# Store schedule on the sync queue and the bias-and-residual loop on the Vector engine rewritten in terms of batches

A Trainium2 kernel in raw Bass, reviewed for correctness before it was run.

## The reference

~~~python
import numpy as np
import jax
import jax.numpy as jnp
def _softmax(x, axis=-1):
    return jax.nn.softmax(x, axis=axis)
def _gelu(x):
    return jax.nn.gelu(x, approximate=True)
def _silu(x):
    return jax.nn.silu(x)
def _sigmoid(x):
    return jax.nn.sigmoid(x)
def _layernorm(x, axis=-1, eps=1e-05):
    m = jnp.mean(x, axis=axis, keepdims=True)
    v = jnp.var(x, axis=axis, keepdims=True)
    return (x - m) / jnp.sqrt(v + eps)
def _scatter_add(tgt, idx, src, axis=0):
    return tgt.at[idx].add(src)
def _segment_sum(src, seg, n):
    return jax.ops.segment_sum(src, seg, n)
kernel_name = 'mk_cond_resid_d1_seqx_r4_5819cd'
def setup_inputs(seed: int=0):
    np.random.seed(seed)
    _w = jnp.asarray
    def _rec_inputs():
        import jax
        import jax.numpy as jnp
        _rk = jax.random.key(seed)
        x = -0.0003929 + 0.9999 * jax.random.normal(jax.random.fold_in(_rk, 1), (16, 256, 256), jnp.float32)
        _lenS = 256 - jax.random.randint(jax.random.fold_in(_rk, 7), (16,), 0, max(1, 256 // 4) + 1, jnp.int32)
        _lenS2 = 256 - jax.random.randint(jax.random.fold_in(_rk, 8), (16,), 0, max(1, 256 // 4) + 1, jnp.int32)
        itok_B_0_63 = jax.random.randint(jax.random.fold_in(_rk, 11), (16,), 0, 64, jnp.int32)
        return (x, itok_B_0_63)
    x, itok_B_0_63 = _rec_inputs()
    def _L0_cond_setup():
        import jax, jax.numpy as jnp
        import numpy as np
        NUM_CATEGORIES = 64
        INPUT_DIM = 256
        HIDDEN_DIM = 256
        B = 64
        S = 64
        key = jax.random.key(seed)
        kx, kc, kw = jax.random.split(key, 3)
        x = jax.random.normal(kx, (B, S, INPUT_DIM), dtype=jnp.float32)
        cat_ids = jax.random.randint(kc, (B,), 0, NUM_CATEGORIES, dtype=jnp.int32)
        W = 0.02 * jax.random.normal(kw, (NUM_CATEGORIES, INPUT_DIM, HIDDEN_DIM), dtype=jnp.float32)
        b = jnp.zeros((NUM_CATEGORIES, HIDDEN_DIM), dtype=jnp.float32)
        return {'x': x, 'cat_ids': cat_ids, 'W': W, 'b': b}
    _L0_cond_all = _L0_cond_setup()
    _L0_cond_in = {k: v for k, v in _L0_cond_all.items() if k in ('W', 'b')}
    del _L0_cond_all
    return {'x': x, 'itok_B_0_63': itok_B_0_63, 'L0_cond_W': _L0_cond_in['W'], 'L0_cond_b': _L0_cond_in['b']}
def reference(x, itok_B_0_63, L0_cond_W, L0_cond_b):
    import jax
    import jax.numpy as jnp
    def _L0_cond_ref(x, cat_ids, W, b):
        import jax, jax.numpy as jnp
        import numpy as np
        NUM_CATEGORIES = 64
        INPUT_DIM = 256
        HIDDEN_DIM = 256
        B = 64
        S = 64
        selected_W = W[cat_ids]
        selected_b = b[cat_ids]
        out = jnp.einsum('bsd,bdh->bsh', x, selected_W) + selected_b[:, None, :]
        return out
    x = x + _L0_cond_ref(x, itok_B_0_63, L0_cond_W, L0_cond_b)
    return x
_drawn_inputs = setup_inputs
def setup_inputs(seed=0):
    import zlib
    import numpy as np
    out = dict(_drawn_inputs(seed))
    spreads = {'L0_cond_b': (0.0, 0.1)}
    factors = {}
    for name, (base, spread) in spreads.items():
        noise = np.random.default_rng([zlib.crc32(name.encode()), seed]).standard_normal(out[name].shape)
        drawn = base * np.exp(spread * noise) if base else spread * noise
        out[name] = jnp.asarray(drawn.astype(out[name].dtype))
    for name, factor in factors.items():
        out[name] = (out[name] * factor).astype(out[name].dtype)
    return out
~~~

## The kernel before

This version passed the check below.

~~~python
from contextlib import ExitStack
import concourse.bass as bass
from concourse import mybir
P = 128
PSUM_BANKS = 8
BANK_COLUMNS = 512
WARM_UP_MATMULS = 10
STORE_BATCHES = 2
def conditional_residual_kernel(nc, x_t, ids, weights, biases, out_t):
    F32 = mybir.dt.float32
    BF16 = mybir.dt.bfloat16
    ALU = mybir.AluOpType
    _, batches, halves, seq = x_t.shape
    categories, dim, hidden = weights.shape
    assert dim == hidden == halves * P and seq <= BANK_COLUMNS
    x_groups = [(0, 1), (1, 2)] + [(b, b + 2) for b in range(2, batches, 2)]
    group_of = {b: g for g, (first, end) in enumerate(x_groups) for b in range(first, end)}
    out_groups = [(b, b + 2) for b in range(0, batches - 2, 2)]
    last_batch = batches - 1
    w_rows = weights.rearrange("c (p k) h -> c p (k h)", k=halves)
    with ExitStack() as ctx:
        def sb(name, shape, dt):
            return ctx.enter_context(nc.sbuf_tensor(name, shape, dt))
        def sem(name):
            return ctx.enter_context(nc.semaphore(name))
        x_sb = sb("x_sb", [P, batches, halves, seq], F32)
        w_sb = sb("w_sb", [P, batches, halves * hidden], F32)
        out_sb = sb("out_sb", [P, batches, halves, seq], F32)
        bias_rows = sb("bias_rows", [categories, hidden], F32)
        bias_t = sb("bias_t", [P, halves, categories], F32)
        identity = sb("identity", [categories, categories], F32)
        zeros = sb("zeros", [P, BANK_COLUMNS], BF16)
        acc = ctx.enter_context(nc.psum_tensor("acc", [P, PSUM_BANKS, BANK_COLUMNS], F32))
        borrowed_unit = PSUM_BANKS - 1
        warm_up_ps = acc[:, borrowed_unit, :]
        bias_ps = acc[:, borrowed_unit, 0:halves * categories].rearrange("p (m c) -> p m c", m=halves)
        x_landed = [sem(f"x_landed{g}") for g in range(len(x_groups))]
        w_landed = [sem(f"w_landed{b}") for b in range(batches)]
        bias_rows_landed = sem("bias_rows_landed")
        zeros_ready = sem("zeros_ready")
        identity_zeroed = sem("identity_zeroed")
        identity_ready = sem("identity_ready")
        bias_transposed = sem("bias_transposed")
        bias_ready = sem("bias_ready")
        product_ready = sem("product_ready")
        sum_ready = sem("sum_ready")
        out_stored = sem("out_stored")
        def load_categories(engine, first, count):
            _, values = nc.values_load_multi_w_load_instructions(
                ids[0:1, bass.ds(first, count)], engines=[engine.engine], min_val=0, max_val=categories - 1,
                skip_runtime_bounds_check_because="an id is a category number, so 0 <= id < categories")
            return list(values)
        def load_x(engine, g):
            first, end = x_groups[g]
            engine.dma_start(x_sb[:, first:end], x_t[:, first:end]).then_inc(x_landed[g], 16)
        block = ctx.enter_context(nc.Block())
        @block.sync
        def _(sp):
            load_x(sp, 0)
            load_x(sp, 1)
            sp.dma_start(bias_rows[:, :], biases).then_inc(bias_rows_landed, 16)
            with sp.Fori(0, len(out_groups)) as i:
                first = i * STORE_BATCHES
                sp.wait_ge(sum_ready, halves * STORE_BATCHES * (i + 1))
                sp.dma_start(out_t[:, bass.ds(first, STORE_BATCHES)],
                             out_sb[:, bass.ds(first, STORE_BATCHES)]).then_inc(out_stored, 16)
            first=14
            sp.wait_ge(sum_ready, halves * (first+1))
            sp.dma_start(out_t[:, first:first+1], out_sb[:, first:first+1]).then_inc(out_stored, 16)
            for m in range(halves):
                sp.wait_ge(sum_ready, halves * last_batch + m + 1)
                sp.dma_start(out_t[:, last_batch, m], out_sb[:, last_batch, m]).then_inc(out_stored, 16)
            sp.wait_ge(out_stored, 16 * (len(out_groups) + halves+1))
        @block.scalar
        def _(act):
            def load_w(b, category):
                act.dma_start(w_sb[:, b, :], w_rows[bass.ds(category, 1), :, :].rearrange("c p n -> (c p) n")
                              ).then_inc(w_landed[b], 16)
            categories_of = load_categories(act, 0, 1)
            load_w(0, categories_of[0])
            load_x(act, 2)
            categories_of += load_categories(act, 1, batches - 1)
            for b in range(1, batches):
                if b > x_groups[2][0] and group_of[b] > group_of[b - 1]:
                    load_x(act, group_of[b])
                load_w(b, categories_of[b])
        @block.gpsimd
        def _(pool):
            pool.memset(identity[:, :], 0.0).then_inc(identity_zeroed, 1)
            pool.wait_ge(identity_zeroed, 1)
            pool.affine_select(out=identity[:, :], in_=identity[:, :], compare_op=ALU.not_equal, fill=1.0,
                               base=0, pattern=[[-1, categories]], channel_multiplier=1).then_inc(identity_ready, 1)
        @block.tensor
        def _(pe):
            pe.wait_ge(zeros_ready, 1)
            for _ in range(WARM_UP_MATMULS):
                nc.tensor.matmul(warm_up_ps, zeros[:, 0:P], zeros[:, :], start=True, stop=True)
            bias_cols = bias_rows[:, :].rearrange("c (p m) -> c m p", m=halves)
            for b in range(batches):
                pe.wait_ge(x_landed[group_of[b]], 16)
                pe.wait_ge(w_landed[b], 16)
                w = w_sb[:, b, :].rearrange("p (k q m) -> p k m q", k=halves, m=halves)
                for m in range(halves):
                    unit = halves * b + m
                    if unit == borrowed_unit:
                        pe.wait_ge(bias_ready, 1)
                    if unit >= PSUM_BANKS:
                        pe.wait_ge(sum_ready, unit - PSUM_BANKS + 1)
                    for k in range(halves):
                        last = nc.tensor.matmul(acc[:, unit % PSUM_BANKS, 0:seq], w[:, k, m, :], x_sb[:, b, k, :],
                                                start=(k == 0), stop=(k == halves - 1))
                    last.then_inc(product_ready, 1)
                if b == 0:
                    pe.wait_ge(identity_ready, 1)
                    pe.wait_ge(bias_rows_landed, 16)
                    for m in range(halves):
                        last = nc.tensor.transpose(bias_ps[:, m, :], bias_cols[:, m, :], identity[:, :])
                    last.then_inc(bias_transposed, 1)
        @block.vector
        def _(dve):
            dve.memset(zeros[:, :], 0.0).then_inc(zeros_ready, 1)
            dve.wait_ge(bias_transposed, 1)
            dve.tensor_copy(bias_t[:, :, :], bias_ps).then_inc(bias_ready, 1)
            dve.wait_ge(bias_ready, 1)
            round_batches = PSUM_BANKS // halves
            with dve.Fori(0, batches // round_batches) as i:
                categories_of = load_categories(dve, i * round_batches, round_batches)
                for unit in range(PSUM_BANKS):
                    b, m = i * round_batches + unit // halves, unit % halves
                    dve.wait_ge(product_ready, i * PSUM_BANKS + (unit + 1))
                    dve.scalar_tensor_tensor(out=out_sb[:, bass.ds(b, 1), m, :], in0=acc[:, unit, 0:seq],
                                             scalar=bias_t[:, m, bass.ds(categories_of[unit // halves], 1)],
                                             in1=x_sb[:, bass.ds(b, 1), m, :], op0=ALU.add, op1=ALU.add).then_inc(sum_ready, 1)
def kernel(x, itok_B_0_63, L0_cond_W, L0_cond_b):
    import numpy as np
    import concourse.bacc as bacc
    from concourse.bass_utils import run_bass_kernel_spmd
    x = np.asarray(x)
    batches, seq, dim = x.shape
    halves = dim // P
    arrays = {
        "x_t": np.ascontiguousarray(x.reshape(batches, seq, P, halves).transpose(2, 0, 3, 1)),
        "ids": np.ascontiguousarray(itok_B_0_63).reshape(1, batches),
        "weights": np.ascontiguousarray(L0_cond_W),
        "biases": np.ascontiguousarray(L0_cond_b),
    }
    nc = bacc.Bacc("TRN2", target_bir_lowering=False, num_devices=1)
    ins = [nc.dram_tensor(name, a.shape, mybir.dt.from_np(a.dtype), kind="ExternalInput").ap()
           for name, a in arrays.items()]
    out = nc.dram_tensor("out_t", arrays["x_t"].shape, mybir.dt.float32, kind="ExternalOutput").ap()
    conditional_residual_kernel(nc, *ins, out)
    result = run_bass_kernel_spmd(nc, [arrays], core_ids=[0]).results[0]["out_t"]
    return np.ascontiguousarray(result.transpose(1, 3, 0, 2)).reshape(batches, seq, dim)
~~~

## The change

The rewrite removes hard-coded batch numbers from the output stores by deriving the loop bounds, the single-batch store and the final completion count from `batches`, `STORE_BATCHES` and `halves`. The Vector loop becomes a nest over batch `j` and half `m` instead of a flat loop over PSUM units, and each dynamic batch slice is built once and shared by its operands. `round_batches` moves to the top of the kernel, and an assertion states which batch counts the loops accept. Order of work and overlap of engines are meant to stay as they were.

~~~diff
--- before.py
+++ after.py
@@ -14,10 +14,10 @@
     categories, dim, hidden = weights.shape
     assert dim == hidden == halves * P and seq <= BANK_COLUMNS
     x_groups = [(0, 1), (1, 2)] + [(b, b + 2) for b in range(2, batches, 2)]
     group_of = {b: g for g, (first, end) in enumerate(x_groups) for b in range(first, end)}
-    out_groups = [(b, b + 2) for b in range(0, batches - 2, 2)]
-    last_batch = batches - 1
+    round_batches = PSUM_BANKS // halves
+    assert batches % STORE_BATCHES == 0 and batches % round_batches == 0
     w_rows = weights.rearrange("c (p k) h -> c p (k h)", k=halves)
     with ExitStack() as ctx:
         def sb(name, shape, dt):
             return ctx.enter_context(nc.sbuf_tensor(name, shape, dt))
@@ -58,20 +58,21 @@
         def _(sp):
             load_x(sp, 0)
             load_x(sp, 1)
             sp.dma_start(bias_rows[:, :], biases).then_inc(bias_rows_landed, 16)
-            with sp.Fori(0, len(out_groups)) as i:
-                first = i * STORE_BATCHES
-                sp.wait_ge(sum_ready, halves * STORE_BATCHES * (i + 1))
-                sp.dma_start(out_t[:, bass.ds(first, STORE_BATCHES)],
-                             out_sb[:, bass.ds(first, STORE_BATCHES)]).then_inc(out_stored, 16)
-            first=14
-            sp.wait_ge(sum_ready, halves * (first+1))
-            sp.dma_start(out_t[:, first:first+1], out_sb[:, first:first+1]).then_inc(out_stored, 16)
+            paired_stores = batches // STORE_BATCHES - 1
+            with sp.Fori(0, paired_stores) as i:
+                group = bass.ds(i * STORE_BATCHES, STORE_BATCHES)
+                sp.wait_ge(sum_ready, (i + 1) * (STORE_BATCHES * halves))
+                sp.dma_start(out_t[:, group], out_sb[:, group]).then_inc(out_stored, 16)
+            last_batch = batches - 1
+            for b in range(paired_stores * STORE_BATCHES, last_batch):
+                sp.wait_ge(sum_ready, halves * (b + 1))
+                sp.dma_start(out_t[:, b], out_sb[:, b]).then_inc(out_stored, 16)
             for m in range(halves):
                 sp.wait_ge(sum_ready, halves * last_batch + m + 1)
                 sp.dma_start(out_t[:, last_batch, m], out_sb[:, last_batch, m]).then_inc(out_stored, 16)
-            sp.wait_ge(out_stored, 16 * (len(out_groups) + halves+1))
+            sp.wait_ge(out_stored, 16 * (paired_stores + STORE_BATCHES - 1 + halves))
         @block.scalar
         def _(act):
             def load_w(b, category):
                 act.dma_start(w_sb[:, b, :], w_rows[bass.ds(category, 1), :, :].rearrange("c p n -> (c p) n")
@@ -121,17 +122,19 @@
             dve.memset(zeros[:, :], 0.0).then_inc(zeros_ready, 1)
             dve.wait_ge(bias_transposed, 1)
             dve.tensor_copy(bias_t[:, :, :], bias_ps).then_inc(bias_ready, 1)
             dve.wait_ge(bias_ready, 1)
-            round_batches = PSUM_BANKS // halves
             with dve.Fori(0, batches // round_batches) as i:
                 categories_of = load_categories(dve, i * round_batches, round_batches)
-                for unit in range(PSUM_BANKS):
-                    b, m = i * round_batches + unit // halves, unit % halves
-                    dve.wait_ge(product_ready, i * PSUM_BANKS + (unit + 1))
-                    dve.scalar_tensor_tensor(out=out_sb[:, bass.ds(b, 1), m, :], in0=acc[:, unit, 0:seq],
-                                             scalar=bias_t[:, m, bass.ds(categories_of[unit // halves], 1)],
-                                             in1=x_sb[:, bass.ds(b, 1), m, :], op0=ALU.add, op1=ALU.add).then_inc(sum_ready, 1)
+                for j in range(round_batches):
+                    b = bass.ds(i * round_batches + j, 1)
+                    for m in range(halves):
+                        bank = halves * j + m
+                        dve.wait_ge(product_ready, i * PSUM_BANKS + (bank + 1))
+                        dve.scalar_tensor_tensor(out=out_sb[:, b, m, :], in0=acc[:, bank, 0:seq],
+                                                 scalar=bias_t[:, m, bass.ds(categories_of[j], 1)],
+                                                 in1=x_sb[:, b, m, :], op0=ALU.add, op1=ALU.add
+                                                 ).then_inc(sum_ready, 1)
 def kernel(x, itok_B_0_63, L0_cond_W, L0_cond_b):
     import numpy as np
     import concourse.bacc as bacc
     from concourse.bass_utils import run_bass_kernel_spmd
~~~

## The check

The check is the build for the chip, then a run in the instruction-level simulator with its race detector on. The run must end, and the outputs must be finite and agree with the reference within bounds. The ways it can end:

A. it passes
B. a data race: two accesses to the same memory (SBUF, PSUM or DRAM) that nothing orders, a PSUM bank conflict among them
C. a semaphore race: a wait that different increments can meet, or an increment or clear that is not ordered with a wait and can change what the wait sees
D. deadlock or hang: instructions wait on each other for ever, whether the build finds the cycle, the simulator stops, or the run times out
E. NaN or inf turns up in an output or on the way
F. wrong values: finite, but they differ from the reference by more than the check allows
G. a read of memory that was never written or still holds another tile's data, or an access out of bounds
H. the build refuses the kernel: no space, an operand or instruction that the hardware rules do not allow, or a check of the builder such as low-precision accumulation
I. the chip stops the program with an error

## The review, before the run

Numbers used throughout: `batches` = 16, `halves` = 2, `seq` = 256, `PSUM_BANKS` = 8. So `round_batches` = 4, `paired_stores` = 7, `last_batch` = 15. The new assertion holds, since 16 % 2 and 16 % 4 are both 0.

**Vector loop against TensorE.** `bank = halves * j + m` with `j` in 0..3 and `m` in 0..1 gives 0..7 in the same order as the old `unit`. The wait `i * PSUM_BANKS + (bank + 1)` runs 1..32 over four trips. TensorE increments `product_ready` once per unit, 32 in all. On trip 2, `j` = 1, `m` = 1, the bank is 3, the wait is 20 and the batch is 9. TensorE's unit for that is 2·9+1 = 19, in bank 19 % 8 = 3, and it is the 20th increment.

**PSUM reuse.** TensorE waits `sum_ready >= unit - PSUM_BANKS + 1` before rewriting a bank. The Vector engine increments `sum_ready` once per unit in the same order as before, so bank 3's unit 19 waits for 12, the completion of unit 11. Bank 7, borrowed for warm-up and bias, is still guarded by `bias_ready` at unit 7. No new bank conflict arises.

**Stores against sums.** Trip `i` waits for `(i + 1) * (STORE_BATCHES * halves)`, which is 4, 8, … 28. It stores batches 2i and 2i+1, whose last sum is number 4i+4. `range(paired_stores * STORE_BATCHES, last_batch)` is `range(14, 15)`, so batch 14 waits for 30. The final halves wait for 31 and 32. Each `out_sb` region is written once and read only after its sums, so no store is early and none is left out.

**Completion count.** The DMAs on `out_stored` number 7 + 1 + 2 = 10, which gives 160. The last wait is `16 * (7 + 2 - 1 + 2)` = 160. It asks for the full total, so no partial mix of increments can satisfy it. `sum_ready` and `product_ready` each have one incrementing engine that works in order.

**Input ordering at the Vector engine.** It reads `x_sb` without its own wait on `x_landed`. The `product_ready` wait follows a TensorE matmul that itself waited on `x_landed[group_of[b]]`. This chain is unchanged. `bias_t` is guarded by `dve.wait_ge(bias_ready, 1)`.

**Shapes and indexing.** `out_t[:, b]` and `out_sb[:, b]` now use an integer index, so both sides are [128, 2, 256] instead of [128, 1, 2, 256]. The same style already stood in `out_t[:, last_batch, m]`. In the Vector instruction, `out_sb[:, b, m, :]` and `x_sb[:, b, m, :]` stay [128, 1, 256] beside `acc[:, bank, 0:seq]`, exactly as the passing version had them. The scalar uses `categories_of[j]`, and the old index `unit // halves` equals `j`.

**Names and scope.** `round_batches` is now an outer variable and is not assigned inside the Vector block, so the closure reads it properly. `out_groups` has no remaining use. `last_batch` is now local to the sync block, its only reader, and is set before use. The Vector `b` is a slice object confined to its own function.

**Operand rules and numerics.** There is still one PSUM tensor input, and the arithmetic stays fp32 with the same order of additions. SBUF and PSUM allocation does not change.

**Least trusted place.** It is `b = bass.ds(i * round_batches + j, 1)`, one slice object now used by four accesses, with `group` likewise shared by both sides of a DMA. The old code already shared the underlying register expression between two separate slices. Nothing rewrites the loop register inside a trip, so each use resolves to the same batch. The product `(i + 1) * 4` replaces `4 * (i + 1)`, and multiplying a loop value from the left was already done in `i * STORE_BATCHES`.

Every wait value, byte range and instruction order matches the version that passed.

Chances: A 95%, B 1%, C 0.5%, D 0.5%, E 0.3%, F 0.7%, G 0.5%, H 1.3%, I 0.2%.

Forecast: A.

## The result

The version passed the check.

## Which parts matter

Each of these was run through the same check:

- the change without its part at lines 125 to 133 (from `round_batches = PSUM_BANKS // halves`) of the kernel before: passed the check

## Why

The change touches two engines: the stores on the sync queue, and the loop nest on the Vector engine. With 16 batches and 2 halves, every count comes out as in the version that passed.

**Stores against sums.** The Vector engine increments `sum_ready` once per unit, in unit order, 32 times. Trip `i` of the store loop waits with `sp.wait_ge(sum_ready, (i + 1) * (STORE_BATCHES * halves))`, which is 4(i+1). It then stores batches 2i and 2i+1, whose last sum is number 4i+4. The seventh trip therefore waits for 28 and stores batches 12 and 13. `range(paired_stores * STORE_BATCHES, last_batch)` is `range(14, 15)`, so batch 14 goes out after 30 sums, and the halves of batch 15 after 31 and 32. Dropping the factor `halves` would have let the first trip store after 2 sums, while batch 1 in `out_sb` could still be unwritten.

**The last wait.** Seven paired stores, one single store and two half stores make 10 DMAs of 16, which is 160. `sp.wait_ge(out_stored, 16 * (paired_stores + STORE_BATCHES - 1 + halves))` asks for 16 · 10 = 160. Without the `- 1` the wait would be 176, a value never reached, and the sync engine would wait for ever. Without the whole `STORE_BATCHES - 1` term it would be 144, which could be met with one DMA's worth of increments outstanding. Ending the single-batch range at `batches` would store batch 15 once more and raise the total to 176, so that 160 no longer proved every store complete.

**Banks against products.** `bank = halves * j + m` visits 0 to 7 in the order TensorE fills them. The wait `i * PSUM_BANKS + (bank + 1)` covers 1 to 32, matching the one `last.then_inc(product_ready, 1)` per unit. Writing `round_batches * j + m` instead would have reached 13, outside the eight banks. Swapping the nest so that `m` was outermost would have changed the order of increments on `sum_ready`, on which both TensorE and the stores depend.

**Bank reuse.** TensorE's line `pe.wait_ge(sum_ready, unit - PSUM_BANKS + 1)` is unchanged. It relies on the n-th sum being that of unit n-1, which the new nest keeps.

**Shared slices.** `b = bass.ds(i * round_batches + j, 1)` serves both the output and the residual operand, and `group` serves both sides of a DMA. The loop value does not change within a trip, so both uses name the same batch.

**What the runs decide.** The full change passed. The change without the Vector loop part also passed, so the new store schedule works with the old Vector loop as well as the new one. The new Vector loop beside the old stores was not run. Neither run tested another batch count or value of `STORE_BATCHES`. The slips named above were not run either; they follow from arithmetic on the code. No run shown measured whether the overlap of engines stayed as it was.

## On a chip

The pass gives no chip timing, so the claim that the overlap is unchanged stays open. For the final wait, the Trainium skill's page "DMA: Bandwidth & Descriptors" says that only a DMA's full 16 increments mean all its data has landed; the code asks for 160 from 10 DMAs, the complete total, so by that page it should hold on a chip as well (not run).

## The review in hindsight

The forecast of A was right. Two steps decided it: the completion count, "The DMAs on `out_stored` number 7 + 1 + 2 = 10, which gives 160", and the trace of one later unit through bank, wait value and batch (bank 3, wait 20, batch 9, unit 19). The first closed both a hang and an early finish, and the second tied the new nest to TensorE's unchanged order.

The review ranked the shared slice objects as the least trusted place and closed that doubt from the code: nothing rewrites the loop value inside a trip. The passing run of the full change agrees. It also checked that `round_batches` is still visible to the Vector block after being moved, which a refactoring can easily break. No real flaw shows in its steps.

## What to carry to other kernels

When hard-coded loop bounds are replaced by derived ones, count every DMA that increments the completion semaphore and compare the total with the final wait: too high hangs, too low can finish early. When a flat loop becomes a nest, check that the order of iterations is the same, because any wait of the form "sum n is done" on another engine relies on it. Trace one middle trip with real numbers for bank, wait value and data slice together.
